# A change to a kernel

A Trainium2 kernel in Tile. Each change is traced through the code before it is run; then its result is given, and at the end why.

## The inputs

The reference program's inputs, by name, type and shape:

~~~text
x: float32 [4, 32, 32, 16]
L0_conv_M: float32 [32, 32, 1, 32, 32, 1]
L0_conv_Wp: float32 [32, 32, 1, 32, 32, 1]
L0_conv_G: float32 [32, 32, 3, 3, 16, 16]
L1_conv_M: float32 [32, 32, 1, 32, 32, 1]
L1_conv_Wp: float32 [32, 32, 1, 32, 32, 1]
L1_conv_G: float32 [32, 32, 3, 3, 16, 16]
L2_conv_M: float32 [32, 32, 1, 32, 32, 1]
L2_conv_Wp: float32 [32, 32, 1, 32, 32, 1]
L2_conv_G: float32 [32, 32, 3, 3, 16, 16]
L3_conv_h0: float32 [16, 16, 1, 1]
L3_conv_numerators: float32 [4, 16, 16, 8, 8]
L3_conv_denumerator: float32 [16, 16, 8, 8]
~~~

## The kernel

This version passes the check below.

~~~python
from contextlib import ExitStack
import concourse.bass as bass
import concourse.tile as tile
from concourse import mybir
from concourse._compat import with_exitstack
F32 = mybir.dt.float32
F32R = mybir.dt.float32r
AF = mybir.ActivationFunctionType
ALU = mybir.AluOpType
AX = mybir.AxisListType
PSUM = bass.MemoryType.PSUM
DRAM = bass.MemoryType.DRAM
P = 128
B, C, S = 4, 16, 32
NBLK = 128
ROW = B * 34
SPAN = 31 * ROW + 3 * 34 + 32
GC = 8
NF = S * (S // 2 + 1)
FCH = [(f, min(P, NF - f)) for f in range(0, NF, P)]
PITCH = 40
HLEN = 8 + S * PITCH
TQ = 4
@with_exitstack
def conv_stack_kernel(ctx, tc, x, M, W, G, den, num, h0, cst, dft, idft, out):
    nc = tc.nc
    const = ctx.enter_context(tc.tile_pool(name="const", bufs=1))
    xp = ctx.enter_context(tc.tile_pool(name="xp", bufs=2))
    work = ctx.enter_context(tc.tile_pool(name="work", bufs=1))
    small = ctx.enter_context(tc.tile_pool(name="small", bufs=2))
    pp = ctx.enter_context(tc.tile_pool(name="patch", bufs=1))
    wp = ctx.enter_context(tc.tile_pool(name="wp", bufs=4))
    gp = ctx.enter_context(tc.tile_pool(name="gp", bufs=1))
    gs = ctx.enter_context(tc.tile_pool(name="gs", bufs=2))
    mp = ctx.enter_context(tc.tile_pool(name="mp", bufs=3))
    junkp = ctx.enter_context(tc.tile_pool(name="junk", bufs=1))
    dram = ctx.enter_context(tc.tile_pool(name="dram", bufs=1, space=DRAM))
    ps = ctx.enter_context(tc.tile_pool(name="ps", bufs=4, space=PSUM))
    def pair_psum():
        return ps.tile([P, 2, 512], F32, tag="pt", name="pt")
    def small_psum():
        return pair_psum()[:, 0, :]
    xs = xp.tile([P, B, NBLK], F32, tag="x", name="x")
    nc.sync.dma_start(out=xs, in_=x)
    cs = const.tile([P, 2, P], F32, name="cs")
    nc.scalar.dma_start(out=cs, in_=cst)
    ident, avg = cs[:, 0, :], cs[:, 1, :]
    ypad = const.tile([P, 3, 4, B, 34], F32, name="ypad")
    nc.gpsimd.memset(ypad, 0.0)
    zrow = const.tile([C, 3 * ROW], F32, name="zrow")
    nc.gpsimd.memset(zrow, 0.0)
    img = dram.tile([C, 3, 34, ROW], F32, name="img")
    for r in (0, 33):
        nc.scalar.dma_start(out=img[:, :, r, :], in_=zrow.rearrange("c (h x) -> c h x", h=3))
    hd = dram.tile([C, C, HLEN], F32, name="hd")
    def group_norm(xt):
        s = small.tile([P, B], F32, tag="s", name="s")
        nc.vector.tensor_reduce(s, xt, AX.X, ALU.add)
        pm = small_psum()
        nc.tensor.matmul(pm[:, :B], lhsT=avg, rhs=s, start=True, stop=True)
        mean = small.tile([P, B], F32, tag="mean", name="mean")
        nc.vector.tensor_copy(mean, pm[:, :B])
        xc = work.tile([P, B, NBLK], F32, tag="xc", name="xc")
        nc.vector.tensor_tensor(
            xc, xt, mean.unsqueeze(2).to_broadcast([P, B, NBLK]), ALU.subtract
        )
        sq = work.tile([P, B, NBLK], F32, tag="sq", name="sq")
        nc.vector.tensor_tensor(sq, xc, xc, ALU.mult)
        ss = small.tile([P, B], F32, tag="ss", name="ss")
        nc.vector.tensor_reduce(ss, sq, AX.X, ALU.add)
        pv = small_psum()
        nc.tensor.matmul(pv[:, :B], lhsT=avg, rhs=ss, start=True, stop=True)
        v = small.tile([P, B], F32, tag="v", name="v")
        nc.vector.tensor_scalar(v, pv[:, :B], 1e-5, None, ALU.add)
        r = small.tile([P, B], F32, tag="r", name="r")
        nc.scalar.activation(r, v, AF.Sqrt)
        ri = small.tile([P, B], F32, tag="ri", name="ri")
        nc.vector.reciprocal(ri, r)
        nc.vector.tensor_tensor(ri, ri, v, ALU.mult)
        nc.vector.tensor_tensor(r, r, ri, ALU.add)
        nc.vector.tensor_scalar(r, r, 0.5, None, ALU.mult)
        rstd = small.tile([P, B], F32, tag="rstd", name="rstd")
        nc.vector.reciprocal(rstd, r)
        y = work.tile([P, B, NBLK], F32, tag="y", name="y")
        nc.vector.tensor_tensor(
            y, xc, rstd.unsqueeze(2).to_broadcast([P, B, NBLK]), ALU.mult
        )
        return y
    def load_patches(y):
        yv = y.rearrange("p b (cc q) -> p cc b q", q=S)
        whole, hi, lo = (ypad[:, k, :, :, 1:33] for k in range(3))
        nc.vector.tensor_copy(whole, yv)
        nc.vector.tensor_copy(hi.bitcast(F32R), yv)
        nc.vector.tensor_tensor(lo, yv, hi, ALU.subtract)
        rows = img[:, :, 1:33, :].rearrange("c h (cc p) x -> p c h cc x", p=8)
        for p in range(8):
            (nc.sync, nc.scalar)[p % 2].dma_start(
                out=rows[p],
                in_=ypad[p * C : (p + 1) * C].rearrange("c h cc b x -> c h cc (b x)"),
            )
        flat = img.rearrange("c h r x -> c h (r x)")
        main = pp.tile([P, 34, B, 34], F32, tag="main", name="main")
        last = pp.tile([P, 34, B, 34], F32R, tag="last", name="last")
        jobs = [(main, 0, t * C, (t // 3) * ROW + t % 3) for t in range(8)]
        jobs += [(last.bitcast(F32), 1 + k % 2, k * C, 2 * ROW + 2) for k in range(8)]
        for n, (to, h, at, shift) in enumerate(jobs):
            (nc.sync, nc.scalar)[n % 2].dma_start(
                out=to[at : at + C].rearrange("c r b x -> c (r b x)")[:, :SPAN],
                in_=flat[:, h, shift : shift + SPAN],
            )
        return main, last
    def load_m(layer, part):
        mt = mp.tile([P, 8, P], F32, tag="mt", name="mt")
        nc.gpsimd.dma_start(out=mt, in_=M[layer][:, part])
        return mt
    def first_term(layer, xt, y):
        py = small_psum()
        for b in range(B):
            nc.tensor.transpose(py[:, bass.ts(b, P)], y[:, b, :], ident)
        yt = work.tile([P, 8, B, C], F32, tag="yt", name="yt")
        nc.vector.tensor_copy(yt, py.rearrange("k (b p c) -> k p b c", b=B, p=8))
        pf = small_psum()
        for pn in range(8):
            mt = load_m(layer, pn)
            for pm in range(8):
                nc.tensor.matmul(
                    pf[:, bass.ts(pn, B * C)],
                    lhsT=mt[:, pm, :],
                    rhs=yt[:, pm].rearrange("k b c -> k (b c)"),
                    start=(pm == 0),
                    stop=(pm == 7),
                )
        ft = work.tile([P, B, 8, C], F32, tag="ft", name="ft")
        nc.vector.tensor_copy(ft, pf.rearrange("k (p b c) -> k b p c", p=8, b=B))
        pb = small_psum()
        for b in range(B):
            nc.tensor.transpose(
                pb[:, bass.ts(b, P)], ft[:, b].rearrange("k p c -> k (p c)"), ident
            )
        xf = work.tile([P, B, NBLK], F32, tag="xf", name="xf")
        nc.vector.tensor_tensor(
            xf, xt, pb.rearrange("p (b n) -> p b n", b=B), ALU.add
        )
        return xf
    def load_g(layer, ch):
        g = gs.tile([P, GC, P], F32, tag="g", name="g")
        g9 = gp.tile([P, GC, P], F32, tag="g9", name="g9")
        cols = bass.ts(ch, GC * P)
        nc.scalar.dma_start(out=g.rearrange("r n m -> r (n m)"), in_=G[layer][:P, cols])
        for t in range(8):
            nc.scalar.dma_start(
                out=g9[t * C : (t + 1) * C].rearrange("r n m -> r (n m)"),
                in_=G[layer][P : P + C, cols],
            )
        mid = g[64 : 64 + C].rearrange("r n (p f) -> r (n p) f", f=C)
        nc.gpsimd.tensor_tensor(
            mid,
            mid,
            ident[64 : 64 + C, 64 : 64 + C].unsqueeze(1).to_broadcast([C, GC * 8, C]),
            ALU.subtract,
        )
        gn = gs.tile([P, GC, P], F32R, tag="gn", name="gn")
        nc.scalar.copy(gn, g9)
        for r in (32, 96):
            lo = gn[r : r + 32]
            nc.vector.tensor_tensor(lo, g9[r : r + 32], lo.bitcast(F32), ALU.subtract)
        return g, gn
    gt = {}
    def next_g(layer, ch):
        layer, ch = layer + ch // (NBLK // GC), ch % (NBLK // GC)
        if layer < 3 and (layer, ch) not in gt:
            gt[layer, ch] = load_g(layer, ch)
    def load_w(layer, blk):
        cc, q = divmod(blk, S)
        wt = wp.tile([P, 2, S * S], F32, tag="w", name="w")
        src = W[layer][cc, :, q : q + 2, :].rearrange("p k m -> p (k m)")
        nc.sync.dma_start(
            out=wt.rearrange("p k m -> p (k m)"),
            in_=src.unsqueeze(1).to_broadcast([8, C, 2 * S * S]),
        )
        return wt
    def conv_layer(layer, xt, side=()):
        y = group_norm(xt)
        main, last = load_patches(y)
        xf = first_term(layer, xt, y)
        for _ in side:
            pass
        acc = work.tile([P, B, NBLK], F32, tag="acc", name="acc")
        jobs = [(blk, a) for blk in range(NBLK) for a in range(2)]
        wt = {}
        def main_taps(job, tiles, start):
            blk, a = job
            for t in range(4):
                nc.tensor.matmul(
                    tiles[t // 2][:, t % 2, :],
                    lhsT=gt[layer, blk // GC][0][:, blk % GC, :],
                    rhs=main[:, bass.ts(t % 2, 16), 2 * a + t // 2, :S],
                    start=start,
                    stop=not start,
                )
        def last_tap(job, tiles, start):
            blk, a = job
            for t in range(4):
                rows = slice(64 * (t % 2), 64 * (t % 2) + 64)
                nc.tensor.matmul(
                    tiles[t // 2][:, t % 2, :],
                    lhsT=gt[layer, blk // GC][1][rows, blk % GC, :],
                    rhs=last[rows, bass.ts(t % 2, 16), 2 * a + t // 2, :S],
                    start=start,
                    stop=not start,
                )
        def second_term(job, tiles):
            blk, a = job
            for t in range(2):
                junk = junkp.tile([P, S * S], F32, tag="junk", name="junk")
                nc.vector.scalar_tensor_tensor(
                    junk,
                    tiles[t].rearrange("p h m -> p (h m)"),
                    0.0,
                    wt[blk // 2][:, blk % 2, :],
                    ALU.min,
                    ALU.mult,
                    accum_out=acc[:, 2 * a + t, blk : blk + 1],
                )
        for one, two in zip(jobs[::2], jobs[1::2]):
            for blk, _ in (one, two):
                if blk % GC == 2:
                    next_g(layer, blk // GC + 1)
                if blk // 2 not in wt:
                    wt[blk // 2] = load_w(layer, blk // 2 * 2)
            p1 = [pair_psum() for _ in range(2)]
            main_taps(one, p1, True)
            p2 = [pair_psum() for _ in range(2)]
            last_tap(one, p1, False)
            last_tap(two, p2, True)
            main_taps(two, p2, False)
            second_term(one, p1)
            second_term(two, p2)
        xn = xp.tile([P, B, NBLK], F32, tag="x", name="x")
        nc.vector.tensor_tensor(xn, xf, acc, ALU.add)
        return xn
    def impulse_response():
        with tc.tile_pool(name="fs", bufs=1) as fs, tc.tile_pool(name="ft", bufs=1) as ft:
            table = fs.tile([65, 2, NF], F32, name="table")
            nc.sync.dma_start(out=table, in_=dft)
            a = fs.tile([65, 2 * P], F32, name="a")
            nc.sync.dma_start(out=a[:64], in_=den)
            nc.gpsimd.memset(a[64:65], 1.0)
            bn = fs.tile([64, 2 * P], F32, name="bn")
            nc.sync.dma_start(out=bn, in_=num)
            h0s = fs.tile([P, 2], F32, name="h0s")
            nc.sync.dma_start(out=h0s, in_=h0)
            hs = fs.tile([P, 2, HLEN], F32, name="hs")
            nc.gpsimd.memset(hs, 0.0)
            H = fs.tile([P, len(FCH), 2, 2 * P], F32, name="H")
            yield
            for ch, (f0, nf) in enumerate(FCH):
                pa, pb = small_psum(), small_psum()
                for ri in range(2):
                    cols = bass.ts(ri, 2 * P)
                    lhs = table[:, ri, f0 : f0 + nf]
                    nc.tensor.matmul(pa[:nf, cols], lhsT=lhs, rhs=a, start=True, stop=True)
                    nc.tensor.matmul(
                        pb[:nf, cols], lhsT=lhs[:64], rhs=bn, start=True, stop=True
                    )
                sa = ft.tile([P, 2, 2 * P], F32, tag="sa", name="sa")
                sb = ft.tile([P, 2, 2 * P], F32, tag="sb", name="sb")
                nc.scalar.copy(sa[:nf], pa[:nf].rearrange("p (r n) -> p r n", r=2))
                nc.scalar.copy(sb[:nf], pb[:nf].rearrange("p (r n) -> p r n", r=2))
                yield
                ar, ai, br, bi = sa[:nf, 0], sa[:nf, 1], sb[:nf, 0], sb[:nf, 1]
                hr, hi = H[:nf, ch, 0], H[:nf, ch, 1]
                d = ft.tile([P, 2 * P], F32, tag="d", name="d")[:nf]
                t = ft.tile([P, 2 * P], F32, tag="t", name="t")[:nf]
                mul = lambda o, u, w: nc.gpsimd.tensor_tensor(o, u, w, ALU.mult)
                mul(d, ar, ar)
                mul(t, ai, ai)
                nc.gpsimd.tensor_tensor(d, d, t, ALU.add)
                nc.vector.reciprocal(d, d)
                mul(hr, br, ar)
                mul(t, bi, ai)
                nc.gpsimd.tensor_tensor(hr, hr, t, ALU.add)
                mul(hr, hr, d)
                mul(hi, bi, ar)
                mul(t, br, ai)
                nc.gpsimd.tensor_tensor(hi, hi, t, ALU.subtract)
                mul(hi, hi, d)
                yield
            for half in range(2):
                ph = [small_psum(), small_psum()]
                for ch, (f0, nf) in enumerate(FCH):
                    for ri in range(2):
                        tb = ft.tile([P, 512], F32, tag="tb", name="tb", bufs=4)
                        nc.sync.dma_start(
                            out=tb[:nf], in_=idft[ri, f0 : f0 + nf, bass.ts(half, 512)]
                        )
                        for ij in range(2):
                            nc.tensor.matmul(
                                ph[ij],
                                lhsT=H[:nf, ch, ri, bass.ts(ij, P)],
                                rhs=tb[:nf],
                                start=(ch == 0 and ri == 0),
                                stop=(ch == len(FCH) - 1 and ri == 1),
                            )
                    yield
                for ij in range(2):
                    to = hs[:, ij, 8:].rearrange("p (q r) -> p q r", r=PITCH)
                    nc.scalar.copy(
                        to[:, bass.ts(half, 16), :S],
                        ph[ij].rearrange("p (q r) -> p q r", r=S),
                    )
                yield
            at = hs[:, :, 8]
            nc.vector.tensor_tensor(at, at, h0s, ALU.add)
            hv = hd.rearrange("(h j) i t -> h (j i) t", h=2)
            for ij in range(2):
                nc.sync.dma_start(out=hv[ij], in_=hs[:, ij, :])
            yield
    def load_toeplitz(k):
        t = tp.tile([P, C, TQ * PITCH], F32, tag="t", name="t")
        hv = hd.rearrange("j i t -> i j t")
        for p in range(8):
            at = 8 + k * TQ * PITCH - p
            (nc.sync, nc.scalar)[p % 2].dma_start(
                out=t[p * C : (p + 1) * C], in_=hv[:, :, at : at + TQ * PITCH]
            )
        return t
    next_g(0, 0)
    xs = conv_layer(0, xs, impulse_response())
    xs = conv_layer(1, xs)
    xs = conv_layer(2, xs)
    y3 = const.tile([P, 4, 31 + S, B], F32, name="y3")
    nc.gpsimd.memset(y3, 0.0)
    y = group_norm(xs)
    nc.vector.tensor_copy(
        y3[:, :, 31:, :], y.rearrange("p b (cc q) -> p cc q b", q=S)
    )
    xr = work.tile([P, 4, S, B], F32, tag="sq", name="xr")
    nc.scalar.copy(xr, xs.rearrange("p b (cc q) -> p cc q b", q=S))
    px = small_psum()
    for cc in range(4):
        nc.tensor.transpose(
            px[:, bass.ts(cc, P)], xr[:, cc].rearrange("p q b -> p (q b)"), ident
        )
    xo = work.tile([P, S, C], F32, tag="xo", name="xo")
    nc.scalar.copy(xo, px.rearrange("n (r j) -> n r j", j=C))
    tp = ctx.enter_context(tc.tile_pool(name="tp", bufs=3))
    po = small_psum()
    pov = po.rearrange("n (j r) -> n j r", j=C)
    for k in range(S // TQ):
        t = load_toeplitz(k)
        for q in range(TQ):
            dq = k * TQ + q
            for cc in range(4):
                nc.tensor.matmul(
                    pov[:, :, 8 * cc :],
                    lhsT=y3[:, cc, 31 - dq : 31 - dq + S, :].rearrange("p q b -> p (q b)"),
                    rhs=t[:, :, q * PITCH : q * PITCH + S - 8 * cc],
                    start=(dq == 0 and cc == 0),
                    stop=(dq == S - 1 and cc == 3),
                )
    nc.vector.tensor_tensor(xo, xo, pov.rearrange("n j r -> n r j"), ALU.add)
    nc.sync.dma_start(out=out, in_=xo)
def _tables():
    import numpy as np
    at = np.arange(P)
    same = (at[:, None] % C) // 2 == (at[None, :] % C) // 2
    cst = np.stack([np.eye(P), same / (16.0 * NBLK)], 1).astype(np.float32)
    kx, ky = (v.ravel() for v in np.meshgrid(np.arange(S // 2 + 1), np.arange(S), indexing="ij"))
    def phase(u, v):
        return 2 * np.pi * ((ky[None] * u[:, None] + kx[None] * v[:, None]) % S) / S
    u, v = (w.ravel() for w in np.meshgrid(np.arange(9), np.arange(9), indexing="ij"))
    inner = (u > 0) & (v > 0)
    ph = phase(u, v)
    dft = np.empty((65, 2, NF))
    for r, f in enumerate((np.cos(ph), -np.sin(ph))):
        dft[:64, r] = f[inner]
        dft[64, r] = f[~inner].sum(0)
    q, p = (w.ravel() for w in np.meshgrid(np.arange(S), np.arange(S), indexing="ij"))
    ph = phase(p, q).T
    w = (np.where((kx == 0) | (kx == S // 2), 1.0, 2.0) / (S * S))[:, None]
    idft = np.stack([w * np.cos(ph), -w * np.sin(ph)])
    return cst, dft.astype(np.float32), idft.astype(np.float32)
def kernel(**inputs):
    import numpy as np
    import concourse.bacc as bacc
    from concourse.bass_utils import run_bass_kernel_spmd
    cst, dft, idft = _tables()
    arrays = {
        "x": np.asarray(inputs["x"]).reshape(B, 4, 8, S, C).transpose(2, 4, 0, 1, 3).reshape(P, B, NBLK)
    }
    for i in range(3):
        m = np.asarray(inputs[f"L{i}_conv_M"]).reshape(4, 8, S, 4, 8, S)
        g = np.asarray(inputs[f"L{i}_conv_G"]).reshape(4, 8, S, 9, C, C)
        arrays[f"M{i}"] = m.transpose(3, 5, 1, 4, 0, 2).reshape(P, 8, 8, P)
        arrays[f"W{i}"] = np.asarray(inputs[f"L{i}_conv_Wp"]).reshape(4, 8, S, S * S)
        arrays[f"G{i}"] = g.transpose(3, 4, 0, 2, 1, 5).reshape(9 * C, NBLK * P)
    d = np.asarray(inputs["L3_conv_denumerator"]).transpose(2, 3, 1, 0)
    n = np.asarray(inputs["L3_conv_numerators"])[0].transpose(2, 3, 1, 0)
    arrays["den"], arrays["num"] = d.reshape(64, 2 * P), n.reshape(64, 2 * P)
    h0 = np.asarray(inputs["L3_conv_h0"]).reshape(C, C).T
    arrays["h0"] = h0.reshape(2, P).T
    arrays.update(cst=cst, dft=dft, idft=idft)
    nc = bacc.Bacc("TRN2", target_bir_lowering=False, num_devices=1)
    arrays = {f"in_{k}_dram": np.ascontiguousarray(v) for k, v in arrays.items()}
    t = {
        k: nc.dram_tensor(k, v.shape, mybir.dt.from_np(v.dtype), kind="ExternalInput").ap()
        for k, v in arrays.items()
    }
    t = {k[3:-5]: v for k, v in t.items()}
    out = nc.dram_tensor("out_0_dram", (P, S, C), F32, kind="ExternalOutput").ap()
    with tile.TileContext(nc) as tc:
        conv_stack_kernel(
            tc, t["x"], *([t[f"{k}{i}"] for i in range(3)] for k in "MWG"),
            t["den"], t["num"], t["h0"], t["cst"], t["dft"], t["idft"], out,
        )
    r = run_bass_kernel_spmd(nc, [arrays], core_ids=[0])
    got = r.results[0]["out_0_dram"].reshape(S, B, S, C)
    return np.ascontiguousarray(got.transpose(1, 2, 0, 3))
~~~

## The check

Each version is built for the chip and then run in the instruction-level simulator with its race detector on. The run must end, and the outputs must be finite and agree with the reference within bounds. A version can fail by a data race, a semaphore race, a deadlock, NaN or inf, wrong values, a read of memory that it has not written, or a refusal by the build. The simulator fills memory that was never written with NaN and refuses most reads of bytes that still belong to an earlier tile. Tile gives a tile its slot at its first write; tiles of one tag take their slots in the order in which the code first writes them, while other ready work may be reordered; a deadlock over slots is found when the kernel is built. The race detector takes semaphore waits and drains, with what follows from them, as order. Queue order serves between TensorE's matmuls and transposes, except in the row-tile case below; on another engine it does not order a compute instruction's write after an earlier compute instruction's read, whatever the distance. It also counts as data races, when nothing orders them, two engines on one PSUM bank and 32-partition quadrant, reads included; two matmuls from different row tiles of one tiling mode into one bank and quadrant; and two Pool instructions in which different Q7 cores both read or both write the same 16 partitions, the cores being counted from each operand's start partition. A wait on an engine's compute instruction covers its earlier compute instructions. Most reads of SBUF or PSUM bytes last written under another tensor's name are refused, padding included.

## Change 1, to the kernel above

~~~diff
--- before.py
+++ after.py
@@ -10,6 +10,7 @@
 AX = mybir.AxisListType
 PSUM = bass.MemoryType.PSUM
 DRAM = bass.MemoryType.DRAM
+SYNC = mybir.DependencyInfo(mybir.DependencyClass.Sync, mybir.DependencyReason.DATA)
 P = 128
 B, C, S = 4, 16, 32
 NBLK = 128
@@ -186,56 +187,42 @@
         for _ in side:
             pass
         acc = work.tile([P, B, NBLK], F32, tag="acc", name="acc")
-        jobs = [(blk, a) for blk in range(NBLK) for a in range(2)]
-        wt = {}
-        def main_taps(job, tiles, start):
-            blk, a = job
-            for t in range(4):
-                nc.tensor.matmul(
-                    tiles[t // 2][:, t % 2, :],
-                    lhsT=gt[layer, blk // GC][0][:, blk % GC, :],
-                    rhs=main[:, bass.ts(t % 2, 16), 2 * a + t // 2, :S],
-                    start=start,
-                    stop=not start,
-                )
-        def last_tap(job, tiles, start):
-            blk, a = job
-            for t in range(4):
-                rows = slice(64 * (t % 2), 64 * (t % 2) + 64)
-                nc.tensor.matmul(
-                    tiles[t // 2][:, t % 2, :],
-                    lhsT=gt[layer, blk // GC][1][rows, blk % GC, :],
-                    rhs=last[rows, bass.ts(t % 2, 16), 2 * a + t // 2, :S],
-                    start=start,
-                    stop=not start,
-                )
-        def second_term(job, tiles):
-            blk, a = job
-            for t in range(2):
-                junk = junkp.tile([P, S * S], F32, tag="junk", name="junk")
-                nc.vector.scalar_tensor_tensor(
-                    junk,
-                    tiles[t].rearrange("p h m -> p (h m)"),
-                    0.0,
-                    wt[blk // 2][:, blk % 2, :],
-                    ALU.min,
-                    ALU.mult,
-                    accum_out=acc[:, 2 * a + t, blk : blk + 1],
-                )
-        for one, two in zip(jobs[::2], jobs[1::2]):
-            for blk, _ in (one, two):
-                if blk % GC == 2:
-                    next_g(layer, blk // GC + 1)
-                if blk // 2 not in wt:
-                    wt[blk // 2] = load_w(layer, blk // 2 * 2)
-            p1 = [pair_psum() for _ in range(2)]
-            main_taps(one, p1, True)
-            p2 = [pair_psum() for _ in range(2)]
-            last_tap(one, p1, False)
-            last_tap(two, p2, True)
-            main_taps(two, p2, False)
-            second_term(one, p1)
-            second_term(two, p2)
+        halves = [(0, 0), (1, 1), (0, 2), (1, 3), (0, 1), (1, 0), (0, 3), (1, 2)]
+        ninth = [(0, 1), (1, 0), (0, 3), (1, 2)]
+        for blk in range(NBLK):
+            if blk % GC == 2:
+                next_g(layer, blk // GC + 1)
+            if blk % 2 == 0:
+                wt = load_w(layer, blk)
+            g, gn = (w[:, blk % GC, :] for w in gt[layer, blk // GC])
+            for a in range(2):
+                pt = [pair_psum() for _ in range(2)]
+                first = {}
+                for n, (r, t) in enumerate(halves + ninth):
+                    rows = slice(64 * r, 64 * r + 64)
+                    w, im = (g, main) if n < 8 else (gn, last)
+                    mm = nc.tensor.matmul(
+                        pt[t // 2][:, t % 2, :],
+                        lhsT=w[rows],
+                        rhs=im[rows, bass.ts(t % 2, 16), 2 * a + t // 2, :S],
+                        start=n < 4,
+                        stop=n >= 8,
+                    )
+                    if n < 4:
+                        first[t] = mm
+                    elif n < 8:
+                        tc.add_manual_dep(mm.ins, first[t].ins.name, SYNC, reason="row tiles")
+                for t in range(2):
+                    junk = junkp.tile([P, S * S], F32, tag="junk", name="junk")
+                    nc.vector.scalar_tensor_tensor(
+                        junk,
+                        pt[t].rearrange("p h m -> p (h m)"),
+                        0.0,
+                        wt[:, blk % 2, :],
+                        ALU.min,
+                        ALU.mult,
+                        accum_out=acc[:, 2 * a + t, blk : blk + 1],
+                    )
         xn = xp.tile([P, B, NBLK], F32, tag="x", name="x")
         nc.vector.tensor_tensor(xn, xf, acc, ALU.add)
         return xn
~~~

### Trace

1. The hunks, in order.
 - `SYNC = mybir.DependencyInfo(...Sync, ...DATA)`: a module constant, with no memory behind it.
 - `conv_layer`: `main_taps`, `last_tap`, `second_term`, `jobs` and the dict `wt` go. A loop over `blk` and `a` replaces them. It issues 12 matmuls with K = 64 into two `pt` tiles (tag "pt", 4 slots of 2 banks), then two `scalar_tensor_tensor`.
 - Operands touched: `g`, `gn`, `main`, `last`, `wt`, `acc`, `junk`. Pools and shapes stay.
 - `tc.add_manual_dep(mm.ins, first[t].ins.name, SYNC, ...)`: four new edges per job.

2. Which bank does each matmul write? A `pt` tile is `[P, 2, 512]` F32, so each half is 512 x 4 = 2048 bytes, one bank. `pt[t // 2][:, t % 2, :]` gives every t its own bank: t0 and t1 in `pt[0]`, t2 and t3 in `pt[1]`. Written as n:(row half, t), the sequence is 0:(0,0), 1:(1,1), 2:(0,2), 3:(1,3), 4:(0,1), 5:(1,0), 6:(0,3), 7:(1,2), 8:(0,1), 9:(1,0), 10:(0,3), 11:(1,2). By bank: t0 gets n0, n5, n9; t1 gets n1, n4, n8; t2 gets n2, n7, n11; t3 gets n3, n6, n10.

3. Are the accumulation flags right? `start=n < 4` falls on n0 to n3, the first matmul of each of the four banks. `stop=n >= 8` falls on n8 to n11, the last of each. Only one group is open per bank, and every matmul writes all 128 output columns onto all four quadrants, so no start clears a neighbouring group's bits. The groups hold.

4. Is the sum the same for the main taps? Each t has both r = 0 and r = 1 among n0 to n7: t0 by n0 and n5, t1 by n4 and n1, t2 by n2 and n7, t3 by n6 and n3. Rows 0..63 plus rows 64..127 of `g` against the same rows of `main` equal the former K = 128 product. The rhs index `bass.ts(t % 2, 16), 2 * a + t // 2, :S` is unchanged and is 16 x 32 = 512 columns.

5. Does the ninth tap survive a change of half? Before, t0 used rows 0..63 and t1 rows 64..127. Now t0 and t2 use 64..127, and t1 and t3 use 0..63. In `load_patches`, `last` takes eight copies with `1 + k % 2` and one shift `2 * ROW + 2`: 16-row groups hi, lo, hi, lo in each half. In `load_g`, `g9` holds eight copies of the same rows. `for r in (32, 96)` turns rows 32..63 and 96..127 into the remainder. So each half holds g_hi with x_hi and x_lo, then g_lo with x_hi and x_lo, and the halves are identical. No value changes.

6. Do two row tiles meet in one bank? The Trainium skill's PSUM page says different row tiles may not write one bank at the same time and that software has to synchronise them. In bank t0 the crossing is n0 (row tile 0) to n5 (row tile 1). In t1 it is n1 to n4, in t2 n2 to n7, in t3 n3 to n6. These four pairs are exactly `4 <= n < 8`, where `add_manual_dep` names `first[t]`. The remaining steps, n5 to n9, n4 to n8, n7 to n11 and n6 to n10, stay in one row tile, where TensorE queue order serves. For n0 against n9, n9 sits behind n5's wait in the queue. Every crossing has an edge.

7. Does the edge point the right way? The signature is `add_manual_dep(from_inst, to_inst.name, ...)`. The sibling `issue_after(ins)` adds an edge to `ins` from each later instruction, so the later one is the "from". Here `mm.ins` is the later matmul and `first[t]` the earlier, so the edge makes n5 wait for n0. This agrees with the bank's write order and forms no cycle. Class Sync asks for a semaphore wait, not just queue order. One thing remains unseen: how the builder joins this edge with the queue-order edge it already draws for the same pair. The printed lines give no sign of the Sync one being dropped.

8. Can that wait hang? The PE queue waits for a matmul it issued at least three places earlier, which needs nothing from after the wait. It completes.

9. Is reuse across jobs safe? Each job takes two of the four slots; first writes go `pt[0]` at n0, `pt[1]` at n2, in tag order. Job 0 takes two slots, job 1 the other two. Job 2 needs a slot of job 0 back, which the `scalar_tensor_tensor` on job 0's `pt[0]` releases. That read waits for both banks' last matmuls, n8 and n9, and a wait on the later covers the earlier, row tiles included. So job 2's n0 follows a Vector read that follows every old write. The last job, blk 127 with a = 1, has `xn` after it through `acc`. The loop neither deadlocks nor races on slots.

10. Does Vector read a bank while TensorE writes it? The read of `pt[0]` may overlap n10 and n11, but these write `pt[1]`, two other banks. No collision.

11. Are loads still in time? `next_g` at `blk % GC == 2` runs before its use: blk 2 loads chunk 1, blk 8 uses it; blk 122 asks for chunk 16, which becomes layer + 1, chunk 0, or nothing at layer 2. Chunk 1's successor, chunk 2, is asked for at blk 10 and takes chunk 0's slot, last read at blk 7. `wt = load_w(layer, blk)` on even blk equals the old `blk // 2 * 2`, and `wt[:, blk % 2, :]` is used on the same two blocks. `junk`, `acc` and the operands of `scalar_tensor_tensor` are as before.

12. Are the K = 64 operands legal? lhsT is `[64, 128]` and rhs `[64, 16, 32]`, both starting at partition 0 or 64, which the skill's TensorE page lists among the allowed tile starts. FP32 pairs with FP32 (`g`, `main`) and F32R with F32R (`gn`, `last`). F32 at start partition 64 is new for this kernel, while F32R there is not; the Trainium skill does not set a dtype limit on row tiles. `w[rows]` after `w[:, blk % GC, :]` stays inside the tile, and the generator's own `w` does not leak.

13. Weighing. Arithmetic, flags, banks, slots and loads all close. The riskiest new access is n4 to n7, a second row tile writing a bank just written by the other; the line `tc.add_manual_dep(mm.ins, first[t].ins.name, SYNC, reason="row tiles")` closes it. The residual doubt is whether that Sync edge really becomes a wait between two instructions of one engine; failing that, it would be a data race. The forecast is a pass.

Verdict before the run: it passes the check (chance of passing: 80 in 100).

### Result

The version failed with a data race.

~~~text
PsumBankConflict: PSUM bank conflict (core 0): PE WRITE(pt_505) and the earlier PE WRITE(pt_505) both use PSUM bank 5, partitions 0-31, and nothing orders them: the earlier instruction is PE instruction #136 and engine PE is only synchronized with PE instructions through #126. PSUM collision: two Tensor Engine matmuls from different row tiles (stationary operands at SBUF partitions 64 and 0, tiling mode 64x128) write the same PSUM bank quadrant (partitions 0-127 and 0-127) without ordering. The PE array runs different row tiles of one tiling mode concurrently; on trn2 this is NRT error 1004 (PSUM_COLLISION) at 4 or more fp32 columns per matmul and silently wrong sums at 1-2 columns.
Prior Instruction I-508 :  PE Matmult out=[dt.float32@pt_505_set+512:[[1024, 128], [1, 512]]] in=[dt.float32@main_156_set+298112:[[4624, 64], [136, 16], [1, 32]], dt.float32@g_102_set+65536:[[1024, 64], [1, 128]]] start_tensor_calc=True stop_tensor_calc=False tile_size=(64, 128) tile_position=(64, 0) 
Current Instruction I-511 :  PE Matmult out=[dt.float32@pt_505_set+512:[[1024, 128], [1, 512]]] in=[dt.float32@main_156_set+2176:[[4624, 64], [136, 16], [1, 32]], dt.float32@g_102_set:[[1024, 64], [1, 128]]] start_tensor_calc=False stop_tensor_calc=False tile_size=(64, 128) tile_position=(0, 0) 
~~~

## Trying a fix

Step 13's residual doubt is this fault: I-508 (n1, tile_position 64) and I-511 (n4, tile_position 0) write t1's bank of pt_505, yet PE is synchronized only through #126, before #136. The Sync edge supplied no wait. All four crossings need an order through another engine; a Vector read supplies it.

~~~diff
--- before.py
+++ after.py
@@ -11,5 +11,4 @@
 PSUM = bass.MemoryType.PSUM
 DRAM = bass.MemoryType.DRAM
-SYNC = mybir.DependencyInfo(mybir.DependencyClass.Sync, mybir.DependencyReason.DATA)
 P = 128
 B, C, S = 4, 16, 32
@@ -198,9 +197,8 @@
             for a in range(2):
                 pt = [pair_psum() for _ in range(2)]
-                first = {}
                 for n, (r, t) in enumerate(halves + ninth):
                     rows = slice(64 * r, 64 * r + 64)
                     w, im = (g, main) if n < 8 else (gn, last)
-                    mm = nc.tensor.matmul(
+                    nc.tensor.matmul(
                         pt[t // 2][:, t % 2, :],
                         lhsT=w[rows],
@@ -209,8 +207,8 @@
                         stop=n >= 8,
                     )
-                    if n < 4:
-                        first[t] = mm
-                    elif n < 8:
-                        tc.add_manual_dep(mm.ins, first[t].ins.name, SYNC, reason="row tiles")
+                    if n == 3:
+                        for pair in pt:
+                            probe = small.tile([P, 2], F32, tag="probe", name="probe")
+                            nc.vector.tensor_copy(probe, pair[:, :, 0])
                 for t in range(2):
                     junk = junkp.tile([P, S * S], F32, tag="junk", name="junk")
~~~

Each probe reads column 0 of both banks of one pair after their first matmuls, and n4 to n7 overwrite those words. Tile must therefore place PE-to-Vector and Vector-to-PE waits on all four crossings. The probe tiles add 16 bytes of data per partition before padding. The main risk is the simulator refusing a read inside an open accumulation group; the PSUM page permits such a synchronised read, so a pass is likely. Chance of passing: 84 in 100.

The patched version stopped with an error in the simulator.

~~~text
RuntimeError: Attempt to read from psum tensor pt_505 but that data is in the middle of an accumulation group. 
~~~

### A second try, on top of the first

The first try's diagnosis stands untested: the build ended, but its patch was at fault. Each `tensor_copy(probe, pair[:, :, 0])` reads both banks of a pair after n0 to n3, whose `stop=n >= 8` is false, so their groups stay open until n8 to n11; the simulator refuses that read of pt_505. The repair can still put another engine between n0 to n3 and n4 to n7, without touching PSUM. SBUF offers it: column 0 of `g` is read by n0 to n3 and again by n4 to n7, rows 0 to 63 and 64 to 127 each time. An in-place Vector copy of that column must wait for the first four as a write after reads, and the next four must wait for it as reads after a write.

~~~diff
--- before.py
+++ after.py
@@ -208,7 +208,5 @@
                     )
                     if n == 3:
-                        for pair in pt:
-                            probe = small.tile([P, 2], F32, tag="probe", name="probe")
-                            nc.vector.tensor_copy(probe, pair[:, :, 0])
+                        nc.vector.tensor_copy(g[:, :1], g[:, :1])
                 for t in range(2):
                     junk = junkp.tile([P, S * S], F32, tag="junk", name="junk")
~~~

The copy rewrites one F32 word per partition with itself, so no value changes. It covers both row halves, hence all four crossings pass through PE-to-Vector and Vector-to-PE waits drawn from data. It adds no tile, no space and no PSUM read. The copy needs nothing issued after it, so no cycle arises. The remaining risk is a fault that the interrupted run has not reached, or tracking of the in-place write; a pass is likely. Chance of passing: 87 in 100.

The patched version passed the check.

The pass confirms that the copy puts waits on all four crossings; the patched version was not run on a chip. It cures the fault, giving up overlap: each of n4 to n7 waits for the copy, and so for all of n0 to n3. Two wordings are too strong. "need an order through another engine": they need a wait or an explicit drain, and another engine is one way. "overwrite those words": n4 to n7 have `start` false and accumulate.

## Why change 1 failed

The rule comes from the message and the skill's PSUM page: different row tiles of one tiling mode may not write one bank and quadrant unsynchronised, and queue order does not serve there. The message does not say why the edge had no effect. The earlier kernel was protected because a bank saw only one 64-row tile, its other matmul using all 128 rows.

The first try met a second rule: the simulator refuses a read of PSUM inside an open accumulation group, even a synchronised one, which the PSUM page says the hardware allows.

The hazard is real: the skill page gives error 1004, here at 512 columns. Whether the reported pair overlaps on a chip, with other matmuls between, was not run.

The trace in hindsight. Step 6 found the right pairs, n1 to n4 among them. It then closed with "Every crossing has an edge", treating a recorded edge as a wait. Step 7 went wrong: "the edge makes n5 wait for n0" is false, since no wait came of it. The step noted that how the builder joins the edge with queue order is unseen, yet leaned on "The printed lines give no sign of the Sync one being dropped". That closes a suspicion on the absence of a rule. Step 8 reasoned about a wait that the program did not contain, and step 6's order of n0 before n9 leaned on it too.

The printed code shows that banks t0 to t3 each take both row halves and that no Vector access or separate `pt` tile stands between the crossings; one call carried all the safety. That call deserved to be the likely fault, not a residual doubt at 80. Step 13 said that the `add_manual_dep` line "closes it", though it did name a data race as the alternative.

To carry over. When a matmul is split into row tiles that accumulate into one PSUM bank and quadrant, check that a single row tile of that tiling mode writes there or that a real wait or an explicit drain stands at each crossing; here a manual Sync edge between two TensorE instructions produced no wait.
